# A change to a kernel

A Trainium2 kernel in Tile for eight cores. Each change is traced through the code before it is run; then its result is given, and at the end why.

## The inputs

From the reference program:

~~~python
kernel_name = 'mk_flamingo_gated_d1_seqx_r8_1472a2'
~~~

The reference program's inputs, by name, type and shape, before any split over the cores:

~~~text
x: bfloat16 [4, 256, 256]
ctx_2048: bfloat16 [4, 1601, 256]
g_xattn: bfloat16 [1]
g_ffn: bfloat16 [1]
L0_xattn_Wq: bfloat16 [256, 256]
L0_xattn_bq: bfloat16 [256]
L0_xattn_Wkv: bfloat16 [256, 512]
L0_xattn_bkv: bfloat16 [512]
L0_xattn_Wp: bfloat16 [256, 256]
L0_xattn_bp: bfloat16 [256]
L0_ffn_router_w: bfloat16 [64, 256]
L0_ffn_gate_up_proj: bfloat16 [64, 128, 256]
L0_ffn_down_proj: bfloat16 [64, 256, 64]
L0_ffn_shared_gate_w: bfloat16 [64, 256]
L0_ffn_shared_up_w: bfloat16 [64, 256]
L0_ffn_shared_down_w: bfloat16 [256, 64]
L0_ffn_shared_expert_gate_w: bfloat16 [1, 256]
~~~

## The kernel

This version passes the check below.

~~~python
import math
import concourse.bass as bass
import concourse.tile as tile
from concourse import mybir
f32 = mybir.dt.float32
bf16 = mybir.dt.bfloat16
f16 = mybir.dt.float16
ALU = mybir.AluOpType
ACT = mybir.ActivationFunctionType
AX = mybir.AxisListType
PSUM = bass.MemoryType.PSUM
RG = [list(range(8))]
NCH = 51
QB = 256
NQB = 4
MAGIC = 12582912.0
LN255 = math.log(255.0)
PAD = -30000.0
LEAD = 15
BETA = 0.0
AXES = ("core_a", "core_b", "hbm")
def input_shard_spec():
    return {
        "L0_ffn_gate_up_proj": (AXES, None, None),
        "L0_ffn_down_proj": (AXES, None, None),
    }
def kernel(tc, ins, outs):
    nc = tc.nc
    ET = mybir.EngineType
    from contextlib import ExitStack
    with ExitStack() as es:
        cp = es.enter_context(tc.tile_pool(name="const", bufs=1))
        wk = es.enter_context(tc.tile_pool(name="work", bufs=2))
        pp = es.enter_context(tc.tile_pool(name="ps", bufs=1, space=PSUM))
        with tc.manual_schedule(engines={ET.PE, ET.Activation, ET.DVE, ET.Pool}):
            body(tc, nc, ins, outs, cp, wk, pp, es)
def body(tc, nc, ins, outs, cp, wk, pp, es):
    from contextlib import ExitStack
    pro = ExitStack()
    pr = pro.enter_context(tc.tile_pool(name="pro", bufs=1))
    tail_pool = []
    out = outs[0][:, :, :].flatten_outer_dims()
    x = ins["x"][:, :, :].flatten_outer_dims()
    ctx = ins["ctx_2048"][:, :, :].flatten_outer_dims()
    def ps2(shape=(128, 1024), dt=f32):
        return pp.tile(list(shape), dt, tag="mx", name="mx", bufs=2)
    def ps1(shape=(128, 512), dt=f32):
        return pp.tile(list(shape), dt, tag="st", name="st", bufs=3)
    def psa(shape=(128, 512), dt=f32):
        return pp.tile(list(shape), dt, tag="acc", name="acc", bufs=1)
    pid = nc.sync.partition_id()
    wqkv = pr.tile([128, 2, 768], bf16, name="wqkv")
    nc.scalar.dma_start(out=wqkv[:, :, 256:768], in_=ins["L0_xattn_Wkv"][:, :].rearrange("(k p) n -> p k n", p=128))
    bkv = pr.tile([128, 512], bf16, name="bkv")
    nc.vector.memset(bkv[:], 0.0)
    nc.scalar.dma_start(out=bkv[0:1, :], in_=ins["L0_xattn_bkv"][:].unsqueeze(0))
    nc.scalar.dma_start(out=wqkv[:, :, 0:256], in_=ins["L0_xattn_Wq"][:, :].rearrange("(k p) n -> p k n", p=128))
    bqb = pr.tile([128, 256], bf16, name="bqb")
    nc.scalar.dma_start(out=bqb[:], in_=ins["L0_xattn_bq"][:].unsqueeze(0).to_broadcast([128, 256]))
    xt = pr.tile([128, 256], bf16, name="xt")
    nc.sync.dma_start(out=xt[:], in_=x[bass.ds(pid * 128, 128), :])
    cxl = pr.tile([128, 7, 256], bf16, tag="c35", name="cxl", bufs=2)
    cmain = ctx[0:6144, :].rearrange("(i r) f -> r i f", i=6)
    nc.sync.dma_start(out=cxl[:, 6, :], in_=ctx[bass.ds(pid * 19 + 6143, 128), :])
    nc.sync.dma_start(out=cxl[:, 0:2, :], in_=cmain[bass.ds(pid * 128, 128), 0:2, :])
    nc.sync.dma_start(out=cxl[:, 2:6, :], in_=cmain[bass.ds(pid * 128, 128), 2:6, :])
    gts = cp.tile([128, 2, 1], bf16, name="gts")
    nc.sync.dma_start(out=gts[:, 0, :], in_=ins["g_xattn"][:].unsqueeze(0).to_broadcast([128, 1]))
    nc.sync.dma_start(out=gts[:, 1, :], in_=ins["g_ffn"][:].unsqueeze(0).to_broadcast([128, 1]))
    gun = pr.tile([128, 8, 256], bf16, name="gun")
    nc.sync.dma_start(out=gun[:], in_=ins["L0_ffn_gate_up_proj"][:, :, :].rearrange("e n f -> n e f"))
    dn = pr.tile([128, 2, 8, 64], bf16, name="dn")
    for k in range(2):
        nc.sync.dma_start(out=dn[:, k], in_=ins["L0_ffn_down_proj"][:, k * 128:(k + 1) * 128, :].rearrange("e p i -> p e i"))
    wp = cp.tile([32, 8, 256], bf16, name="wp")
    nc.sync.dma_start(out=wp[:], in_=ins["L0_xattn_Wp"][:, :].rearrange("(r p) f -> p r f", p=32))
    bp = cp.tile([1, 256], bf16, name="bp")
    nc.sync.dma_start(out=bp[:], in_=ins["L0_xattn_bp"][:].unsqueeze(0))
    rwn = cp.tile([65, 256], bf16, name="rwn")
    nc.sync.dma_start(out=rwn[0:64, :], in_=ins["L0_ffn_router_w"][:, :])
    nc.sync.dma_start(out=rwn[64:65, :], in_=ins["L0_ffn_shared_expert_gate_w"][:, :])
    sgun = cp.tile([128, 256], bf16, name="sgun")
    nc.sync.dma_start(out=sgun[0:64, :], in_=ins["L0_ffn_shared_gate_w"][:, :])
    nc.sync.dma_start(out=sgun[64:128, :], in_=ins["L0_ffn_shared_up_w"][:, :])
    sdn = cp.tile([128, 2, 64], bf16, name="sdn")
    nc.sync.dma_start(out=sdn[:], in_=ins["L0_ffn_shared_down_w"][:, :].rearrange("(k p) i -> p k i", p=128))
    xm = cp.tile([128, NQB, 256], bf16, name="xm")
    xmv = x.rearrange("(q s) f -> s q f", q=NQB)
    for j in range(4):
        nc.sync.dma_start(out=xm[32 * j:32 * j + 32], in_=xmv[bass.ds(pid * 32, 32), :, :])
    identf = cp.tile([128, 128], f32, name="identf")
    nc.gpsimd.memset(identf[:], 1.0)
    nc.gpsimd.affine_select(out=identf[:], in_=identf[:], compare_op=ALU.is_equal, fill=0.0, base=0, pattern=[[-1, 128]], channel_multiplier=1)
    identb = cp.tile([128, 128], bf16, name="identb")
    nc.gpsimd.tensor_copy(identb[:], identf[:])
    identh = cp.tile([128, 128], f16, name="identh")
    nc.gpsimd.tensor_copy(identh[:], identf[:])
    onesb = cp.tile([128, 128], bf16, name="onesb")
    nc.gpsimd.memset(onesb[:], 1.0)
    chalf = cp.tile([128, 1], f32, name="chalf")
    nc.gpsimd.memset(chalf[:], -0.5)
    cmagic = cp.tile([128, 1], f32, name="cmagic")
    nc.gpsimd.memset(cmagic[:], MAGIC)
    cnmagic = cp.tile([128, 1], f32, name="cnmagic")
    nc.gpsimd.memset(cnmagic[:], -MAGIC)
    onesf = cp.tile([1, 2], f32, name="onesf")
    nc.gpsimd.memset(onesf[:], 1.0)
    onesh = cp.tile([128, 32], f16, name="onesh")
    nc.gpsimd.memset(onesh[:], 1.0)
    c1024 = cp.tile([128, 128], f16, name="c1024")
    nc.gpsimd.memset(c1024[:], 1024.0)
    qaug = cp.tile([128, 8, 2, 4, 32], f16, name="qaug")
    kaug = pr.tile([128, 2, NCH, 32], f16, name="kaug")
    padm = cp.tile([128, 2], f32, name="padm")
    def late_constants():
        nc.gpsimd.memset(qaug[:], 0.0)
        nc.gpsimd.memset(qaug[:, :, :, :, 18:19], 1.0)
        nc.gpsimd.memset(kaug[:], 0.0)
        nc.gpsimd.memset(kaug[:, :, :, 16:18], 1.0)
        nc.gpsimd.memset(padm[:], 0.0)
        nc.gpsimd.affine_select(out=padm[:, 0:1], in_=padm[:, 0:1], compare_op=ALU.is_ge, fill=PAD, base=-1, pattern=[[0, 1]], channel_multiplier=1)
        nc.gpsimd.affine_select(out=padm[:, 1:2], in_=padm[:, 1:2], compare_op=ALU.is_ge, fill=PAD, base=-14, pattern=[[0, 1]], channel_multiplier=1)
        nc.gpsimd.affine_select(out=padm[:, 1:2], in_=padm[:, 1:2], compare_op=ALU.is_ge, fill=PAD, base=18, pattern=[[0, 1]], channel_multiplier=-1)
        for h in range(2):
            nc.gpsimd.tensor_copy(kaug[:, h, 48, 18:19], padm[:, 0:1])
            nc.gpsimd.tensor_copy(kaug[:, h, 50, 18:19], padm[:, 1:2])
    sel = cp.tile([128, 2, 18], f32, name="sel")
    sel4 = cp.tile([128, 32], bf16, name="sel4")
    selA = cp.tile([128, 2, 32], f32, name="selA")
    selS = cp.tile([128, 32], f32, name="selS")
    gmask = cp.tile([128, 4, 16], f32, name="gmask")
    corrT = cp.tile([32, 2], f32, name="corrT")
    def selectors():
        nc.gpsimd.memset(sel[:], 0.0)
        nc.gpsimd.memset(selA[:], 0.0)
        nc.gpsimd.memset(selS[:], 0.0)
        nc.gpsimd.memset(gmask[:], 0.0)
        for j in range(2):
            nc.gpsimd.memset(selS[64 + 32 * j:65 + 32 * j, :], 1.0)
        for j in range(4):
            rows = slice(32 * j, 32 * j + 32)
            for h in range(2):
                if j < 2:
                    nc.gpsimd.tensor_copy(sel[rows, h, 0:16], identf[rows, 32 * j + 16 * h:32 * j + 16 * h + 16])
                else:
                    nc.gpsimd.tensor_copy(sel[rows, h, 14 + j:15 + j], identf[rows, 32 * j:32 * j + 1])
            nc.gpsimd.tensor_copy(sel4[rows, :], identf[rows, 32 * j:32 * j + 32])
    ksend = pr.tile([128, 8, 8, 32], f16, tag="c4", name="ksend", bufs=2)
    vsend = pr.tile([128, 8, 7, 32], f32, name="vsend")
    xT = pr.tile([128, 2, 128], bf16, name="xT")
    cxT = pr.tile([128, 7, 2, 128], bf16, tag="c35", name="cxT", bufs=2)
    s6 = cp.tile([128, 6], f32, name="s6")
    mv = cp.tile([128, 2], f32, name="mv")
    ve = cp.tile([128, 1], f32, name="ve")
    rs4 = cp.tile([128, 1], f32, name="rs4")
    bq4 = pr.tile([128, 256], f32, name="bq4")
    def ctx_tr(c0, c1, eng):
        pt = ps1((128, 4, 2, 128), bf16)
        for c in range(c0, c1):
            for k in range(2):
                nc.tensor.transpose(pt[:, c - c0, k, :], cxl[:, c, k * 128:(k + 1) * 128], identb[:])
        f = nc.scalar.copy if eng == 0 else nc.vector.tensor_copy
        f(cxT[:, c0:c1], pt[:, 0:c1 - c0])
    def kv_proj(dst, c):
        nc.tensor.matmul(dst, lhsT=onesb[:], rhs=bkv[:], start=True, stop=False)
        for k in range(2):
            nc.tensor.matmul(dst, lhsT=cxT[:, c, k, :], rhs=wqkv[:, k, 256:768], start=False, stop=(k == 1))
    def quant(dst, src, g0, n):
        sh = [128, n, 16]
        sc = pr.tile(sh, f32, name=f"qs{n}", bufs=2)
        rc = pr.tile(sh, f32, name=f"qr{n}", bufs=2)
        t1 = pr.tile(sh + [16], f32, name=f"qt{n}", bufs=2)
        s4 = src.rearrange("p n (g d) -> p n g d", d=16)
        nc.vector.tensor_reduce(out=sc[:], in_=s4, axis=AX.X, op=ALU.max, apply_absolute_value=True)
        nc.vector.tensor_scalar(out=sc[:], in0=sc[:], scalar1=1.0 / 127.0, scalar2=1e-8, op0=ALU.mult, op1=ALU.max)
        nc.vector.reciprocal(rc[:], sc[:])
        nc.vector.tensor_tensor(out=t1[:], in0=s4, in1=rc[:].unsqueeze(3).to_broadcast(sh + [16]), op=ALU.mult)
        fl = t1[:].rearrange("p n g d -> p (n g d)")
        nc.scalar.activation(fl, fl, ACT.Identity, bias=cmagic[:])
        yield
        nc.vector.tensor_scalar(out=fl, in0=fl, scalar1=MAGIC - 127.0, scalar2=MAGIC + 127.0, op0=ALU.max, op1=ALU.min)
        for i in range(n):
            nc.vector.scalar_tensor_tensor(
                out=ksend[:, :, g0 + i, :].rearrange("p s (h d) -> p s h d", h=2),
                in0=t1[:, i].rearrange("p (s h) d -> p s h d", h=2), scalar=-MAGIC,
                in1=sc[:, i].rearrange("p (s h) -> p s h", h=2).unsqueeze(3).to_broadcast([128, 8, 2, 16]),
                op0=ALU.add, op1=ALU.mult)
        yield
    nc.vector.bn_stats(s6[:], xt[:])
    nc.vector.bn_aggr(mv[:], s6[:])
    nc.vector.tensor_scalar(out=ve[:], in0=mv[:, 1:2], scalar1=1e-5, scalar2=None, op0=ALU.add)
    nc.gpsimd.tensor_tensor(out=rs4[:], in0=ve[:], in1=chalf[:], op=ALU.pow)
    nc.gpsimd.tensor_scalar(out=rs4[:], in0=rs4[:], scalar1=-0.25, scalar2=0.0, op0=ALU.mult, op1=ALU.add)
    nc.gpsimd.tensor_scalar(out=bq4[:], in0=bqb[:], scalar1=0.25, scalar2=0.0, op0=ALU.mult, op1=ALU.add)
    late_constants()
    def kvpair(cs):
        t = ps2((128, 2, 512))
        for n, c in enumerate(cs):
            kv_proj(t[:, n, :], c)
        return t
    def vout(t, n, c):
        nc.scalar.copy(vsend[:, :, c, :], t[:, n, 256:512].rearrange("p (s m) -> p s m", s=8))
    pt = ps1((128, 4, 2, 128), bf16)
    for k in range(2):
        nc.tensor.transpose(pt[:, 1, k, :], xt[:, k * 128:(k + 1) * 128], identb[:])
    for k in range(2):
        nc.tensor.transpose(pt[:, 0, k, :], cxl[:, 6, k * 128:(k + 1) * 128], identb[:])
    nc.scalar.copy(xT[:], pt[:, 1])
    nc.scalar.copy(cxT[:, 6], pt[:, 0])
    ctx_tr(0, 2, 0)
    ctx_tr(2, 6, 1)
    pcs = psa()
    for k in range(2):
        nc.tensor.matmul(pcs[:, 0:256], lhsT=onesb[:], rhs=wqkv[:, k, 0:256], start=(k == 0), stop=(k == 1))
    csb = pr.tile([128, 256], f32, name="csb")
    nc.scalar.copy(csb[:], pcs[:, 0:256])
    tD = ps2((128, 2, 512))
    for k in range(2):
        nc.tensor.matmul(tD[:, 1, 0:256], lhsT=xT[:, k, :], rhs=wqkv[:, k, 0:256], start=(k == 0), stop=(k == 1))
    kv_proj(tD[:, 0, :], 6)
    kq = pr.tile([128, 2, 256], f32, name="kq")
    nc.vector.scalar_tensor_tensor(out=kq[:, 1, :], in0=csb[:], scalar=mv[:, 0:1], in1=tD[:, 1, 0:256], op0=ALU.mult, op1=ALU.subtract)
    nc.vector.scalar_tensor_tensor(out=kq[:, 1, :], in0=kq[:, 1, :], scalar=rs4[:], in1=bq4[:], op0=ALU.mult, op1=ALU.add)
    nc.scalar.copy(kq[:, 0, :], tD[:, 0, 0:256])
    vout(tD, 0, 6)
    qD = quant(None, kq[:], 6, 2)
    tA = kvpair((0, 1))
    next(qD)
    qA = quant(None, tA[:, :, 0:256], 0, 2)
    next(qA)
    next(qD)
    vout(tA, 0, 0)
    vout(tA, 1, 1)
    tB = kvpair((2, 3))
    qB = quant(None, tB[:, :, 0:256], 2, 2)
    next(qB)
    next(qA)
    vout(tB, 0, 2)
    vout(tB, 1, 3)
    tC = kvpair((4, 5))
    qC = quant(None, tC[:, :, 0:256], 4, 2)
    next(qC)
    next(qB)
    next(qC)
    vout(tC, 0, 4)
    vout(tC, 1, 5)
    recvk = pr.tile([128, 8, 256], f16, tag="c4", name="recvk", bufs=2)
    recvv = pr.tile([128, 8, 224], f32, name="recvv")
    with tc.collective(replica_groups=RG, shared_outs=[recvk[:]], sems=1) as cc:
        inc = cc.remote_dma_broadcast_einops(recvk[:], ksend[:].rearrange("p s c n -> p (s c n)"), remote_sem=cc.sems[0], rearrange="R p (S t) -> S p R t")
        cc.wait_inc(cc.sems[0], inc, acquire=[recvk[:]])
    with tc.collective(replica_groups=RG, shared_outs=[recvv[:]], sems=1) as cc:
        inc = cc.remote_dma_broadcast_einops(recvv[:], vsend[:].rearrange("p s c n -> p (s c n)"), remote_sem=cc.sems[0], rearrange="R p (S t) -> S p R t")
        cc.wait_inc(cc.sems[0], inc, acquire=[recvv[:]])
    selectors()
    rk = recvk[:].rearrange("p r (c h d) -> p r c h d", c=8, h=2)
    KT = [cp.tile([128, 1920], f16, name=f"KT{h}") for h in range(2)]
    QT1 = [cp.tile([128, 1024], f16, name=f"QT1_{h}") for h in range(2)]
    QT2 = [cp.tile([128, 1024], f16, name=f"QT2_{h}") for h in range(2)]
    def k_copy(h, eng, i0, i1):
        for i in range(i0, i1):
            eng(kaug[:, h, 8 * i:8 * i + 8, 0:16], rk[:, :, i, h, :])
    def k_rest(h, eng):
        for c, r in ((48, 0), (49, 7), (50, 6)):
            eng(kaug[:, h, c, 0:16], rk[:, r, 6, h, :])
    def k_tr(h, b, eng):
        pt = ps1((128, 4, 128), f16)
        for i in range(4):
            c = (b * 4 + i) * 4
            nc.tensor.transpose(pt[:, i, :], kaug[:, h, c:c + 4, :].rearrange("p c n -> p (c n)"), identh[:])
        eng(KT[h][:, b * 512:(b + 1) * 512], pt[:].rearrange("p i n -> p (i n)"))
    def k_tr_rest(h, eng):
        pt = ps1((32, 3, 128), f16)
        for i in range(3):
            nc.tensor.transpose(pt[:, i, :], kaug[:, h, 48 + i, :], identh[:])
        eng(KT[h][0:32, 1536:1920], pt[:].rearrange("p i n -> p (i n)"))
    def q_copy(h, eng):
        for rep in range(4):
            eng(qaug[:, :, h, rep, 0:16], rk[:, :, 7, h, :])
    def qtr(dst, t, h):
        nc.tensor.transpose(dst, qaug[:, t, h, :, :].rearrange("p r c -> p (r c)"), identh[:])
    def q_tr(h, t0, n, eng):
        pt = ps1((128, 512), f16)
        for t in range(n):
            qtr(pt[:, t * 128:(t + 1) * 128], t0 + t, h)
        eng(QT1[h][:, t0 * 128:(t0 + n) * 128], pt[:, 0:n * 128])
    V, S, G = nc.vector.tensor_copy, nc.scalar.copy, nc.gpsimd.tensor_copy
    q_copy(0, V)
    k_copy(0, V, 0, 6)
    k_rest(0, S)
    q_tr(0, 0, 2, S)
    k_tr(0, 0, V)
    k_tr(0, 1, S)
    k_tr(0, 2, S)
    k_tr_rest(0, S)
    q_copy(1, S)
    k_copy(1, G, 0, 6)
    k_rest(1, G)
    pmax = cp.tile([128, 2, 8, 8], f32, name="pmax")
    nm = cp.tile([128, 2, 8], f32, name="nm")
    vi = cp.tile([128, NCH, 32], f16, name="vi")
    svb = cp.tile([128, 32], f32, name="svb")
    corr = cp.tile([128, 32], f32, name="corr")
    units = [(qb, h) for qb in range(NQB) for h in range(2)]
    def p1_steps(qb, h):
        lt = lambda j, t: QT1[h][32 * j:32 * j + 32, t * 128:(t + 1) * 128]
        kt = lambda j, a, b: KT[h][32 * j:32 * j + 32, a:b]
        def full(t, g):
            def f():
                two = ps2()
                j0, blk = 2 * (g % 2), g // 2
                for q in range(2):
                    nc.tensor.matmul(two[:, q * 512:(q + 1) * 512], lhsT=lt(j0 + q, t), rhs=kt(j0 + q, blk * 512, (blk + 1) * 512), start=True, stop=True)
                nc.vector.tensor_reduce(out=pmax[:, h, t, g:g + 1], in_=two[:], axis=AX.X, op=ALU.max)
            return f
        def rest():
            two = ps2((128, 2, 512))
            ts = slice(2 * qb, 2 * qb + 2)
            for i in range(2):
                nc.tensor.matmul(two[:, i, 0:275], lhsT=lt(0, 2 * qb + i), rhs=kt(0, 1536, 1811), start=True, stop=True)
            nc.vector.tensor_reduce(out=pmax[:, h, ts, 6], in_=two[:, :, 0:275], axis=AX.X, op=ALU.max)
            nc.vector.tensor_reduce(out=nm[:, h, ts], in_=pmax[:, h, ts, 0:7], axis=AX.X, op=ALU.max, negate=True)
            nb4 = nm[:, h, ts].unsqueeze(2).to_broadcast([128, 2, 4])
            nc.vector.tensor_scalar(out=qaug[:, ts, h, :, 16], in0=nb4, scalar1=LN255, scalar2=None, op0=ALU.add)
            nc.vector.scalar_tensor_tensor(out=qaug[:, ts, h, :, 17], in0=nb4, scalar=LN255, in1=qaug[:, ts, h, :, 16], op0=ALU.add, op1=ALU.subtract)
        return [full(2 * qb + g // 6, g % 6) for g in range(12)] + [rest]
    def qt2(qb, h):
        pt = ps1((128, 256), f16)
        for t2 in range(2):
            qtr(pt[:, t2 * 128:(t2 + 1) * 128], 2 * qb + t2, h)
        nc.scalar.copy(QT2[h][:, qb * QB:(qb + 1) * QB], pt[:])
    lo = [(((0, 2 * b), (0, 2 * b + 1)), ((1, 2 * b), (1, 2 * b + 1))) for b in range(6)]
    hi = [(((2, 2 * b), (2, 2 * b + 1)), ((3, 2 * b), (3, 2 * b + 1))) for b in range(6)]
    last = (((0, 12), (0, 13)), ((0, 14),))
    cid = lambda j, i: 4 * i + j if i < 12 else 36 + i
    accS = {}
    orecvs = {}
    ust = {}
    def st_fill(u, k, prs):
        qb, h = units[u]
        d = ust[(u, k)] = {"chunks": [cid(j, i) for pr in prs for (j, i) in pr]}
        n = len(d["chunks"]) * 256
        E = d["E"] = wk.tile([128, 1024], f16, name="E", bufs=5)
        off = 0
        dsts = []
        for pr in prs:
            dst = ps1()
            for q, (j, i) in enumerate(pr):
                nc.tensor.matmul(dst[:, q * 256:(q + 1) * 256], lhsT=KT[h][32 * j:32 * j + 32, i * 128:(i + 1) * 128], rhs=QT2[h][32 * j:32 * j + 32, qb * QB:(qb + 1) * QB], start=True, stop=True)
            m = len(pr) * 256
            nc.scalar.activation(E[:, off:off + m], dst[:, 0:m], ACT.Exp)
            off += m
        R = d["R"] = wk.tile([128, 1024], f16, name="R", bufs=4)
        nc.gpsimd.tensor_scalar(out=R[:, 0:n], in0=E[:, 0:n], scalar1=1.0, scalar2=1024.0, op0=ALU.mult, op1=ALU.add)
    def accmm(u, k):
        if u not in accS:
            accS[u] = [psa(), None]
        acc = accS[u][0]
        d = ust[(u, k)]
        n = len(d["chunks"])
        def av(q):
            g = q % 2
            nc.tensor.matmul(acc[32 * g:32 * g + 32, 0:256], lhsT=vi[:, d["chunks"][q], :], rhs=d["R"][:, q * 256:(q + 1) * 256], start=(k == 0 and q < 2), stop=True, skip_group_check=True)
        def sm(q):
            g = 3 if q == 3 else 2
            nc.tensor.matmul(acc[32 * g:32 * g + 32, 0:256], lhsT=onesh[:], rhs=d["E"][:, q * 256:(q + 1) * 256], start=(k == 0 and q in (0, 3)), stop=True, skip_group_check=True)
        for f, q in ((sm, 0), (av, 0), (av, 1), (sm, 1), (av, 2), (av, 3), (sm, 2), (sm, 3)):
            if q < n:
                f(q)
    def acc_out(u):
        a = wk.tile([128, 256], f32, name=f"accS{units[u][1]}", bufs=2)
        nc.scalar.copy(a[:], accS[u][0][:, 0:256])
        accS[u][1] = a
    def exchange(qb, src):
        orecv = wk.tile([32, 8, 32], bf16, name="orecv", bufs=4)
        with tc.collective(replica_groups=RG, shared_outs=[orecv[:]], sems=1) as cc:
            inc = cc.remote_dma_broadcast_einops(orecv[:], src[:], remote_sem=cc.sems[0], rearrange="R p (S t) -> S p R t")
            cc.wait_inc(cc.sems[0], inc, acquire=[orecv[:]])
        orecvs[qb] = orecv
    def finish(qb):
        po = ps1((128, 4, 18))
        for t in range(2):
            for h in range(2):
                nc.tensor.matmul(po[:, 2 * t + h, :], lhsT=accS[2 * qb + h][1][:, t * 128:(t + 1) * 128], rhs=sel[:, h, :], start=True, stop=True)
        r4 = wk.tile([128, 4, 1], f32, name="r4")
        nc.vector.tensor_reduce(out=r4[:, :, 0], in_=po[:, :, 16:18], axis=AX.X, op=ALU.add)
        nc.vector.reciprocal(r4[:], r4[:])
        nc.vector.tensor_scalar(out=r4[:], in0=r4[:], scalar1=1e-8, scalar2=None, op0=ALU.max)
        pn = wk.tile([128, 2, 32], f32, name="pn")
        pg = pn[:].rearrange("p t (h d) -> p (t h) d", h=2)
        nc.vector.tensor_tensor(out=pg.rearrange("p (t h) d -> p t h d", h=2), in0=po[:, :, 0:16].rearrange("p (t h) d -> p t h d", h=2), in1=corr[:].rearrange("p (h d) -> p h d", h=2).unsqueeze(1).to_broadcast([128, 2, 2, 16]), op=ALU.subtract)
        nc.vector.tensor_tensor(out=pg, in0=pg, in1=r4[:].to_broadcast([128, 4, 16]), op=ALU.mult)
        yield
        pt = ps1()
        for t in range(2):
            nc.tensor.transpose(pt[0:32, t * 128:(t + 1) * 128], pn[:, t, :], identf[:])
        pay = wk.tile([32, 256], bf16, name="pay", bufs=4)
        nc.scalar.copy(pay[:], pt[0:32, 0:256])
        yield
        yield
        yield
        exchange(qb, pay)
    tg = cp.tile([128, 2], f32, name="tg")
    hg = cp.tile([128, 1], f32, name="hg")
    wsend = pr.tile([128, 3072], bf16, name="wsend")
    wall = cp.tile([128, 8, 3072], bf16, name="wall")
    rwT = cp.tile([128, 2, 65], f32, name="rwT")
    sgT = cp.tile([128, 2, 128], bf16, name="sgT")
    sdT = cp.tile([64, 256], bf16, name="sdT")
    vfl = recvv[:].rearrange("p r n -> p (r n)")
    def v_scale():
        vm = cp.tile([128, 32], f32, name="vm")
        nc.vector.tensor_reduce(out=vm[:], in_=vfl.rearrange("p (c n) -> p n c", n=32), axis=AX.X, op=ALU.max, apply_absolute_value=True)
        yield
        yield
        pv = ps1()
        nc.tensor.transpose(pv[0:32, 0:128], vm[:], identf[:])
        vmx = cp.tile([32, 1], f32, name="vmx")
        nc.vector.tensor_reduce(out=vmx[:], in_=pv[0:32, 0:128], axis=AX.X, op=ALU.max)
        vmb = cp.tile([32, 128], f32, name="vmb")
        nc.vector.tensor_scalar(out=vmb[:], in0=identf[0:32, :], scalar1=0.0, scalar2=vmx[:], op0=ALU.mult, op1=ALU.add)
        yield
        pv2 = ps1()
        nc.tensor.matmul(pv2[:, 0:32], lhsT=vmb[:], rhs=identf[0:32, 0:32], start=True, stop=True)
        nc.vector.tensor_scalar(out=svb[:], in0=pv2[:, 0:32], scalar1=1.0 / 127.0, scalar2=1e-8, op0=ALU.mult, op1=ALU.max)
        rvb = cp.tile([128, 32], f32, name="rvb")
        nc.vector.reciprocal(rvb[:], svb[:])
        nc.gpsimd.tensor_tensor(out=vfl.rearrange("p (c n) -> p c n", n=32), in0=vfl.rearrange("p (c n) -> p c n", n=32), in1=rvb[:].unsqueeze(1).to_broadcast([128, 56, 32]), op=ALU.mult)
        yield
        yield
        yield
        yield
        nc.scalar.activation(vfl, vfl, ACT.Identity, bias=cmagic[:])
        vq = pr.tile([128, 8, 7, 32], f16, tag="c35", name="vq", bufs=2)
        vqf = vq[:].rearrange("p r c n -> p (r c n)")
        nc.scalar.activation(vqf, vfl, ACT.Identity, bias=cnmagic[:])
        yield
        yield
        yield
        for i in range(6):
            nc.vector.tensor_scalar(out=vi[:, 8 * i:8 * i + 8, :], in0=vq[:, :, i, :], scalar1=-127.0, scalar2=127.0, op0=ALU.max, op1=ALU.min)
        for c, r in ((48, 0), (49, 7), (50, 6)):
            nc.vector.tensor_scalar(out=vi[:, c, :], in0=vq[:, r, 6, :], scalar1=-127.0, scalar2=127.0, op0=ALU.max, op1=ALU.min)
        yield
        pv = ps1()
        for c in range(NCH):
            nc.tensor.matmul(pv[:, 0:32], lhsT=c1024[:], rhs=vi[:, c, :], start=(c == 0), stop=(c == NCH - 1))
        nc.vector.tensor_tensor(out=corr[:], in0=pv[:, 0:32], in1=svb[:], op=ALU.mult)
        nc.vector.tensor_tensor(out=sel[:, :, 0:16], in0=sel[:, :, 0:16], in1=svb[:].rearrange("p (h d) -> p h d", h=2), op=ALU.mult)
        yield
        pc = ps1()
        nc.tensor.matmul(pc[0:32, 0:2], lhsT=corr[0:1, :], rhs=onesf[:], start=True, stop=True)
        nc.vector.tensor_reduce(out=corrT[:], in_=identf[0:32, 0:32].rearrange("p (h c) -> p h c", h=2), axis=AX.X, op=ALU.add)
        nc.vector.tensor_tensor(out=corrT[:], in0=corrT[:], in1=pc[0:32, 0:2], op=ALU.mult)
        for h in range(2):
            nc.gpsimd.tensor_copy(selA[:, h, 16 * h:16 * h + 16], sel[:, h, 0:16])
    def w_gu(k):
        pt = ps1((128, 8, 128), bf16)
        for e in range(8):
            nc.tensor.transpose(pt[:, e, :], gun[:, e, k * 128:(k + 1) * 128], identb[:])
        for gu in range(2):
            nc.scalar.copy(wsend[:, gu * 1024 + k * 512:gu * 1024 + (k + 1) * 512].rearrange("p (e i) -> p e i", e=8), pt[:, :, gu * 64:(gu + 1) * 64])
    def w_dn():
        pt = ps1((128, 4, 2, 128), bf16)
        for p in range(4):
            for k in range(2):
                nc.tensor.transpose(pt[:, p, k, :], dn[:, k, 2 * p:2 * p + 2, :].rearrange("p e i -> p (e i)"), identb[:])
        nc.scalar.copy(wsend[:, 2048:3072], pt[:].rearrange("p q k n -> p (q k n)"))
    def w_gather():
        with tc.collective(replica_groups=RG, shared_outs=[wall[:]], sems=1) as cc:
            inc = cc.remote_dma_broadcast_einops(wall[:], wsend[:], remote_sem=cc.sems[0], repeat="R p f -> S p R f")
            cc.wait_inc(cc.sems[0], inc, acquire=[wall[:]])
    def w_small():
        pt = ps1((128, 1024), bf16)
        for k in range(2):
            nc.tensor.transpose(pt[:, k * 66:k * 66 + 65], rwn[:, k * 128:(k + 1) * 128], identb[0:65, 0:65])
            nc.tensor.transpose(pt[:, 256 + k * 128:256 + (k + 1) * 128], sgun[:, k * 128:(k + 1) * 128], identb[:])
            nc.tensor.transpose(pt[0:64, 512 + k * 128:512 + (k + 1) * 128], sdn[:, k, :], identb[:])
        nc.scalar.copy(rwT[:], pt[:, 0:132].rearrange("p (k n) -> p k n", k=2)[:, :, 0:65])
        nc.scalar.copy(sgT[:].rearrange("p k n -> p (k n)"), pt[:, 256:512])
        nc.scalar.copy(sdT[:], pt[0:64, 512:768])
        nc.scalar.activation(tg[:].unsqueeze(2), gts[:], ACT.Tanh)
        nc.scalar.mul(hg[:], tg[:, 1:2], 0.5)
        for j in range(4):
            rows = slice(32 * j, 32 * j + 32)
            nc.gpsimd.tensor_copy(gmask[rows, j, :], hg[rows, :].to_broadcast([32, 16]))
    class Buf:
        def __init__(self, tag):
            self.tag, self.owner, self.users = tag, None, []
    class Op:
        pass
    ops = []
    hist = {t: [] for t in ("mx", "st", "acc", "E", "R", "tb", "th")}
    nbuf = {"mx": 2, "st": 3, "acc": 1, "E": 5, "R": 4, "tb": 4, "th": 3}
    def op(engs, fn, deps=(), alloc=(), use=()):
        o = Op()
        o.engs, o.fn, o.alloc, o.end, o.eng, o.bonus = engs, fn, list(alloc), None, None, 0.0
        o.deps = [d for d in deps if d is not None] + [b.owner for b in use if b.owner is not None]
        for b in alloc:
            b.owner = o
            b.users.append(o)
        for b in use:
            b.users.append(o)
        ops.append(o)
        return o
    def run_ops():
        path = {}
        for o in reversed(ops):
            path[o] = max(path.get(o, 0.0), o.bonus) + min(o.engs.values())
            for d in o.deps:
                path[d] = max(path.get(d, 0.0), path[o] + 0.2)
        left = list(ops)
        free = {}
        def start(o):
            t = {e: free.get(e, 0.0) for e in o.engs}
            before = list(o.deps)
            n = {}
            for b in o.alloc:
                i = len(hist[b.tag]) + n.get(b.tag, 0) - nbuf[b.tag]
                n[b.tag] = n.get(b.tag, 0) + 1
                if i >= 0:
                    if i >= len(hist[b.tag]):
                        return None
                    before += hist[b.tag][i].users
            for d in before:
                if d.end is None:
                    return None
                for e in t:
                    t[e] = max(t[e], d.end + (0.08 if e == d.eng else 0.2))
            return t
        while left:
            cand = []
            for o in left:
                t = start(o)
                if t is not None:
                    e = min(t, key=lambda e: t[e] + o.engs[e])
                    cand.append((t[e], o, e))
            good = [c for c in cand if not any(a[2] == c[2] and path[a[1]] > path[c[1]] + 1.0 and a[0] < c[0] + BETA * c[1].engs[c[2]] for a in cand)]
            t0 = min(c[0] for c in good)
            t, o, e = max((c for c in good if c[0] <= t0 + 0.1), key=lambda c: path[c[1]])
            for b in o.alloc:
                hist[b.tag].append(b)
            o.eng, o.end = e, t + o.engs[e]
            free[e] = o.end
            left.remove(o)
            if o.fn is not None:
                o.fn(e)
    copier = {"S": nc.scalar.copy, "V": nc.vector.tensor_copy}
    elementwise = {"V": nc.vector, "G": nc.gpsimd}
    yo3 = cp.tile([96, 256], bf16, name="yo3")
    def tail_ops(qb, arrived):
        T = {}
        def tt(shape, dt, name):
            if name not in T:
                T[name] = tail_pool[0].tile(shape, dt, name=name, bufs=4)
            return T[name]
        tb = Buf("tb")
        tth = Buf("th")
        small, tag = (ps1, "st") if qb == 3 else (ps2, "mx")
        def out_proj(hf):
            def f(e):
                orecv = orecvs[qb]
                if hf == 0:
                    po = T["po"] = small()
                    nc.tensor.matmul(po[:, 0:256], lhsT=onesb[0:1, :], rhs=bp[:], start=True, stop=False, skip_group_check=True)
                po = T["po"]
                for r in range(4 * hf, 4 * hf + 4):
                    for j in range(4):
                        nc.tensor.matmul(po[32 * j:32 * j + 32, 0:256], lhsT=orecv[:, r, :], rhs=wp[:, r, :], start=False, stop=(r == 7), skip_group_check=True)
            return f
        def x1_stats(e):
            x1 = tt([128, 256], f32, "x1")
            nc.vector.scalar_tensor_tensor(out=x1[:], in0=T["po"][:, 0:256], scalar=tg[:, 0:1], in1=xm[:, qb, :], op0=ALU.mult, op1=ALU.add)
            s6 = tt([128, 6], f32, "ts6")
            nc.vector.bn_stats(s6[:], x1[:])
            m2 = tt([128, 2], f32, "tm2")
            nc.vector.bn_aggr(m2[:], s6[:])
            r2 = tt([128, 1], f32, "tr2")
            nc.vector.tensor_scalar(out=r2[:], in0=m2[:, 1:2], scalar1=1e-5, scalar2=None, op0=ALU.add)
        def rstd(e):
            nc.gpsimd.tensor_tensor(out=T["tr2"][:], in0=T["tr2"][:], in1=chalf[:], op=ALU.pow)
        def norm(e):
            hh = tt([128, 256], f32, "hh")
            nc.vector.tensor_scalar(out=hh[:], in0=T["x1"][:], scalar1=T["tm2"][:, 0:1], scalar2=T["tr2"][:], op0=ALU.subtract, op1=ALU.mult)
        def h_tr(e):
            ph = T["ph"] = small()
            for k in range(2):
                nc.tensor.transpose(ph[:, k * 128:(k + 1) * 128], T["hh"][:, k * 128:(k + 1) * 128], identf[:])
        def h_b(e):
            hTb = tt([128, 2, 128], bf16, "hTb")
            copier[e](hTb[:].rearrange("p k n -> p (k n)"), T["ph"][:, 0:256])
        def h_f(e):
            hT = tt([128, 2, 128], f32, "hT")
            copier[e](hT[:].rearrange("p k n -> p (k n)"), T["ph"][:, 0:256])
        def logits(e):
            pl = T["pl"] = small()
            for k in range(2):
                nc.tensor.matmul(pl[:, 0:65], lhsT=T["hT"][:, k, :], rhs=rwT[:, k, :], start=(k == 0), stop=(k == 1))
            for k in range(2):
                nc.tensor.matmul(pl[:, 128:256], lhsT=T["hTb"][:, k, :], rhs=sgT[:, k, :], start=(k == 0), stop=(k == 1))
        def lg_copy(e):
            lg = tt([128, 256], f32, "lg")
            copier[e](lg[:, 0:65], T["pl"][:, 0:65])
            copier[e](lg[:, 128:256], T["pl"][:, 128:256])
        def top8(e):
            lg = T["lg"]
            t8 = tt([128, 8], f32, "t8")
            nc.vector.max(t8[:], lg[:, 0:64])
            nmx = tt([128, 1], f32, "nmx")
            nc.vector.tensor_scalar(out=nmx[:], in0=t8[:, 0:1], scalar1=-1.0, scalar2=None, op0=ALU.mult)
            lr = tt([128, 64], f32, "lr")
            nc.vector.match_replace(lr[:], t8[:], lg[:, 0:64], -1e30)
        def exps(e):
            lg = T["lg"]
            ea = tt([128, 64], f32, "ea")
            eb = tt([128, 64], f32, "eb")
            nc.scalar.activation(ea[:], lg[:, 0:64], ACT.Exp, bias=T["nmx"][:])
            nc.scalar.activation(eb[:], T["lr"][:], ACT.Exp, bias=T["nmx"][:])
        def shared_tanh(e):
            lg = T["lg"]
            sg = tt([128, 1], f32, "sg")
            ths = tt([128, 64], f32, "ths")
            nc.scalar.activation(sg[:], lg[:, 64:65], ACT.Tanh, scale=0.5)
            nc.scalar.activation(ths[:], lg[:, 128:192], ACT.Tanh, scale=0.5)
        def weights(e):
            cm = tt([128, 64], f32, "cm")
            cs = tt([128, 1], f32, "cs")
            nc.vector.scalar_tensor_tensor(out=cm[:], in0=T["ea"][:], scalar=1.0, in1=T["eb"][:], op0=ALU.mult, op1=ALU.subtract, accum_out=cs[:])
            nc.vector.reciprocal(cs[:], cs[:])
            nc.vector.scalar_tensor_tensor(out=cm[:], in0=cm[:], scalar=cs[:], in1=gmask[:].rearrange("p j e -> p (j e)"), op0=ALU.mult, op1=ALU.mult)
            cw = tt([128, 16], f32, "cw")
            nc.vector.tensor_reduce(out=cw[:], in_=cm[:].rearrange("p (j e) -> p e j", j=4), axis=AX.X, op=ALU.add)
        def shared(e):
            lg, sg, ths = T["lg"], T["sg"], T["ths"]
            nc.gpsimd.tensor_scalar(out=sg[:], in0=sg[:], scalar1=0.5, scalar2=0.5, op0=ALU.mult, op1=ALU.add)
            nc.gpsimd.tensor_tensor(out=sg[:], in0=sg[:], in1=hg[:], op=ALU.mult)
        def shared2(e):
            lg, sg, ths = T["lg"], T["sg"], T["ths"]
            nc.vector.scalar_tensor_tensor(out=ths[:], in0=ths[:], scalar=1.0, in1=lg[:, 128:192], op0=ALU.add, op1=ALU.mult)
            acts = tt([128, 64], bf16, "acts")
            nc.vector.scalar_tensor_tensor(out=acts[:], in0=ths[:], scalar=sg[:], in1=lg[:, 192:256], op0=ALU.mult, op1=ALU.mult)
        def gate_up(par, gu, k):
            def f(e):
                if gu == 0 and k == 0:
                    T["gu", par] = ps2((128, 2, 512))
                t = T["gu", par]
                w0 = gu * 1024 + k * 512
                for j in range(4):
                    nc.tensor.matmul(t[32 * j:32 * j + 32, gu, :], lhsT=T["hTb"][:, k, 0:32], rhs=wall[:, 2 * j + par, w0:w0 + 512], start=(k == 0), stop=(k == 1), skip_group_check=True)
            return f
        def tanh(par):
            def f(e):
                if par == 0 or "th" not in T:
                    T["th"] = tail_pool[0].tile([128, 2, 512], f32, name="th", bufs=3)
                nc.scalar.activation(T["th"][:, par, :], T["gu", par][:, 0, :], ACT.Tanh, scale=0.5)
            return f
        def gated(par, st):
            def f(e):
                t, th = T["gu", par], T["th"]
                if st == 0:
                    nc.vector.scalar_tensor_tensor(out=th[:, par, :], in0=th[:, par, :], scalar=1.0, in1=t[:, 0, :], op0=ALU.add, op1=ALU.mult)
                else:
                    nc.vector.tensor_tensor(out=th[:, par, :], in0=th[:, par, :], in1=t[:, 1, :], op=ALU.mult)
            return f
        def weigh(qt):
            def f(e):
                act = tt([128, 1024], bf16, "act")
                elementwise[e].tensor_tensor(out=act[:, qt * 256:(qt + 1) * 256].rearrange("p (e i) -> p e i", e=4), in0=T["th"][:, qt // 2, qt % 2 * 256:qt % 2 * 256 + 256].rearrange("p (e i) -> p e i", e=4), in1=T["cw"][:, qt * 4:qt * 4 + 4].unsqueeze(2).to_broadcast([128, 4, 64]), op=ALU.mult)
            return f
        def act_tr(hf):
            def f(e):
                pa = T["pa", hf] = small((128, 1024), bf16)
                for b in range(4):
                    nc.tensor.transpose(pa[:, b * 128:(b + 1) * 128], T["act"][:, (hf * 4 + b) * 128:(hf * 4 + b + 1) * 128], identb[:])
                if hf == 1:
                    nc.tensor.transpose(pa[0:64, 512:640], T["acts"][:], identb[:])
            return f
        def a_copy(hf):
            def f(e):
                aT = tt([128, 8, 128], bf16, "aT")
                copier[e](aT[:].rearrange("p b n -> p (b n)")[:, hf * 512:(hf + 1) * 512], T["pa", hf][:, 0:512])
            return f
        def as_copy(e):
            asT = tt([64, 128], bf16, "asT")
            copier[e](asT[:], T["pa", 1][0:64, 512:640])
        def down(hf):
            def f(e):
                if hf == 0:
                    T["y"] = small()
                y = T["y"]
                for b in range(4 * hf, 4 * hf + 4):
                    for j in range(4):
                        w0 = 2048 + (b % 4) * 256
                        nc.tensor.matmul(y[32 * j:32 * j + 32, 0:256], lhsT=T["aT"][:, b, 32 * j:32 * j + 32], rhs=wall[:, 2 * j + b // 4, w0:w0 + 256], start=(b == 0), stop=(b == 7), skip_group_check=True)
                if hf == 1:
                    nc.tensor.matmul(y[0:32, 0:256], lhsT=T["asT"][:, 0:32], rhs=sdT[:], start=False, stop=True, skip_group_check=True)
            return f
        def y_copy(e):
            ysb = tt([128, 256], bf16, "ysb")
            copier[e](ysb[:], T["y"][:, 0:256])
        c0 = 32 * (qb % 3)
        def y_sum(e):
            T["pf"] = small()
            nc.tensor.matmul(T["pf"][c0:c0 + 32, 0:256], lhsT=sel4[:], rhs=T["ysb"][:], start=True, stop=True)
        def y_out(e):
            dst = yo3[c0:c0 + 32, :] if qb < 3 else tt([32, 256], bf16, "yo")[:]
            nc.vector.tensor_tensor(out=dst, in0=T["pf"][c0:c0 + 32, 0:256], in1=T["x1"][c0:c0 + 32, :], op=ALU.add)
        b_po, b_ph, b_pl, b_a0, b_a1, b_y, b_f = [Buf(tag) for _ in range(7)]
        b_g0, b_g1 = Buf("mx"), Buf("mx")
        first = len(ops)
        op({"T": 0.55}, out_proj(0), [arrived], [tb, b_po])
        o = op({"T": 0.45}, out_proj(1), [], [], [b_po])
        o = op({"V": 1.25}, x1_stats, [o], [], [b_po])
        o = op({"G": 0.5}, rstd, [o])
        o = op({"V": 0.33}, norm, [o])
        o = op({"T": 0.4}, h_tr, [o], [b_ph])
        hb = op({"S": 0.27, "V": 0.33}, h_b, [], [], [b_ph])
        hf = op({"V": 0.33, "S": 0.27}, h_f, [], [], [b_ph])
        op({"T": 0.8}, logits, [hb, hf], [b_pl])
        lgc = op({"S": 0.28, "V": 0.4}, lg_copy, [], [], [b_pl])
        t8 = op({"V": 0.45}, top8, [lgc])
        ex = op({"S": 0.5}, exps, [t8])
        w = op({"V": 0.7}, weights, [ex])
        ws, th = [], None
        for par, b in enumerate((b_g0, b_g1)):
            m = None
            for gu in range(2):
                for k in range(2):
                    m = op({"T": 0.44}, gate_up(par, gu, k), [hb, m], [] if m else [b], [b] if m else [])
                if gu == 0:
                    th = op({"S": 0.48}, tanh(par), [m, th], [] if par else [tth], [b, tth] if par else [b])
            g = op({"V": 0.62}, gated(par, 0), [th], [], [b, tth])
            g = op({"V": 0.62}, gated(par, 1), [g, m], [], [b])
            ws += [op({"V": 0.33, "G": 0.52}, weigh(2 * par + q), [g, w], [], [tth]) for q in range(2)]
        sht = op({"S": 0.25}, shared_tanh, [lgc])
        sh = op({"G": 0.35}, shared, [sht])
        sh = op({"V": 0.4}, shared2, [sh, sht])
        op({"T": 0.3}, act_tr(0), ws[0:2], [b_a0])
        c_0 = op({"S": 0.48, "V": 0.34}, a_copy(0), [], [], [b_a0])
        op({"T": 0.4}, act_tr(1), ws[2:4] + [sh], [b_a1])
        c_1 = op({"S": 0.48, "V": 0.34}, a_copy(1), [], [], [b_a1])
        c_2 = op({"S": 0.16, "V": 0.16}, as_copy, [], [], [b_a1])
        d0 = op({"T": 0.5}, down(0), [c_0], [b_y])
        d1 = op({"T": 0.6}, down(1), [c_1, c_2, d0], [], [b_y])
        yc = op({"S": 0.27, "V": 0.33}, y_copy, [d1], [], [b_y])
        op({"T": 0.12}, y_sum, [yc], [b_f], [tb])
        o = op({"V": 0.34}, y_out, [], [], [b_f, tb])
        for a in ops[first:]:
            a.bonus = (6.0, 0.0, 0.0, 50.0)[qb]
        return o, T, ops[first]
    def gather(src, dst, stores):
        def f(e):
            every = tail_pool[0].tile(list(dst), bf16, name=f"every{len(stores)}")
            with tc.collective(replica_groups=RG, shared_outs=[every[:]], sems=1) as cc:
                inc = cc.remote_dma_broadcast_einops(every[:], src(), remote_sem=cc.sems[0], repeat="R p f -> S p R f")
                cc.wait_inc(cc.sems[0], inc, acquire=[every[:]])
            for qb, p0 in stores:
                nc.sync.dma_start(out=out[qb * QB:(qb + 1) * QB, :].rearrange("(r p) f -> p r f", p=32), in_=every[p0:p0 + 32])
        return f
    def last_finish():
        F = {}
        def mm(h):
            def f(e):
                po = F["po", h] = ps1((32, 2, 256))
                a = accS[6 + h][1]
                nc.tensor.matmul(po[:, 1, :], lhsT=selS[:], rhs=a[:], start=True, stop=True, skip_group_check=True)
                nc.tensor.matmul(po[:, 0, :], lhsT=selA[:, h, :], rhs=a[:], start=True, stop=True, skip_group_check=True)
            return f
        def rec(h):
            def f(e):
                fr = tail_pool[0].tile([32, 2, 256], f32, name="fr", bufs=2)
                r, F["n", h] = fr[:, 0, :], fr[:, 1, :]
                F["r", h] = r
                nc.vector.reciprocal(r, F["po", h][:, 1, :])
                nc.vector.tensor_scalar(out=r, in0=r, scalar1=1e-8, scalar2=None, op0=ALU.max)
            return f
        def nrm(h):
            def f(e):
                nc.vector.scalar_tensor_tensor(out=F["n", h], in0=F["po", h][:, 0, :], scalar=corrT[:, h:h + 1], in1=F["r", h], op0=ALU.subtract, op1=ALU.mult)
            return f
        def add(e):
            F["pay"] = wk.tile([32, 256], bf16, name="pay", bufs=4)
            nc.vector.tensor_tensor(out=F["pay"][:], in0=F["n", 0], in1=F["n", 1], op=ALU.add)
        def exch(e):
            exchange(3, F["pay"])
        return mm, rec, nrm, add, exch
    def endgame(s0):
        accop, prev = {}, None
        Eb, Rb = {}, {}
        for s in range(s0 - 3, s0):
            Eb[s], Rb[s] = Buf("E"), Buf("R")
            hist["E"].append(Eb[s])
            hist["R"].append(Rb[s])
        accb = {6: Buf("acc"), 7: Buf("acc")}
        hist["acc"].append(accb[6])
        Rop = {}
        state = {}
        def acc_op(s, prev):
            u, k = divmod(s, 13)
            al = [accb[7]] if u == 7 and k == 0 else []
            us = [accb[6]] if u == 6 else [accb[7]]
            us = [] if al else us
            return op({"T": 0.56}, lambda e: accmm(u, k), [prev, Rop.get(s)], al, us + [Eb[s], Rb[s]])
        def out_op(u, prev):
            return op({"S": 0.27}, lambda e: acc_out(u), [prev], [], [accb[u]])
        def qt_op():
            b = Buf("st")
            def a(e):
                pt = state["pt"] = ps1((128, 256), f16)
                for t2 in range(2):
                    qtr(pt[:, t2 * 128:(t2 + 1) * 128], 6 + t2, 1)
            def c(e):
                copier[e](QT2[1][:, 3 * QB:4 * QB], state["pt"][:])
            first = op({"V": 1.4}, None)
            op({"T": 0.3}, a, [first], [b])
            return op({"S": 0.27, "V": 0.33}, c, [], [], [b])
        def step(s, prs, q):
            u, k = divmod(s, 13)
            qb, h = units[u]
            d = ust[(u, k)] = {"chunks": [cid(j, i) for pr in prs for (j, i) in pr]}
            n = len(d["chunks"]) * 256
            bs = [Buf("st") for _ in prs]
            Eb[s], Rb[s] = Buf("E"), Buf("R")
            d["ps"] = []
            def st(x):
                def f(e):
                    dst = ps1()
                    d["ps"].append(dst)
                    for qq, (j, i) in enumerate(prs[x]):
                        nc.tensor.matmul(dst[:, qq * 256:(qq + 1) * 256], lhsT=KT[h][32 * j:32 * j + 32, i * 128:(i + 1) * 128], rhs=QT2[h][32 * j:32 * j + 32, qb * QB:(qb + 1) * QB], start=True, stop=True)
                return f
            def ex(x):
                def f(e):
                    if x == 0:
                        d["E"] = wk.tile([128, 1024], f16, name="E", bufs=5)
                    m = len(prs[x]) * 256
                    nc.scalar.activation(d["E"][:, x * 512:x * 512 + m], d["ps"][x][:, 0:m], ACT.Exp)
                return f
            def rnd(e):
                R = d["R"] = wk.tile([128, 1024], f16, name="R", bufs=4)
                elementwise[e].tensor_scalar(out=R[:, 0:n], in0=d["E"][:, 0:n], scalar1=1.0, scalar2=1024.0, op0=ALU.mult, op1=ALU.add)
            for x in range(2):
                op({"T": 0.14}, st(x), [q, bs[0].owner], [bs[x]])
            e0 = op({"S": 0.49}, ex(0), [], [Eb[s]], [bs[0]])
            e1 = op({"S": 0.49}, ex(1), [e0], [], [bs[1], Eb[s]])
            Rop[s] = op({"G": 1.03, "V": 0.5}, rnd, [e1], [Rb[s]], [Eb[s]])
        q7 = None
        los, his = cur
        for s in range(s0, NS):
            u, k = divmod(s, 13)
            if k == 0:
                los, his = list(lo), list(hi)
                q7 = qt_op()
            prs = last if k == 12 else (None, None)
            if k < 12:
                a = (his if len(his) >= len(los) else los)
                prs = a.pop(0)
            step(s, prs, q7 if u == 7 else None)
        mm, rec, nrm, add, exch = last_finish()
        fin = []
        for s in range(s0 - 3, NS):
            prev = acc_op(s, prev)
            if s % 13 == 12:
                u = s // 13
                h = u - 6
                o = out_op(u, prev)
                b = Buf("st")
                o = op({"T": 0.9}, mm(h), [o], [b])
                r = op({"V": 0.75}, rec(h), [], [], [b])
                fin.append(op({"V": 0.4}, nrm(h), [r], [], [b]))
        o = op({"V": 0.3}, add, fin)
        o = op({"G": 1.0}, exch, [o])
        a2a = op({"N": 1.4}, None, [o])
        t3, T3, f3 = tail_ops(3, a2a)
        ts = [tail_ops(qb, f3 if qb == 9 else None)[0] for qb in range(3)]
        o = op({"G": 1.0}, gather(lambda: yo3[:], (96, 8, 256), [(0, 0), (1, 32), (2, 64)]), ts + [a2a])
        g = op({"G": 1.0}, gather(lambda: T3["yo"][:], (32, 8, 256), [(3, 0)]), [t3])
        op({"N": 4.0}, None, [g]).bonus = 50.0
        pro.close()
        tail_pool.append(es.enter_context(tc.tile_pool(name="tail", bufs=1)))
        run_ops()
    p1 = []
    for u, (qb, h) in enumerate(units):
        sts = p1_steps(qb, h)
        p1 += [(f, u if k == 12 else None) for k, f in enumerate(sts)]
    ready = {}
    def run_p1(i):
        if i < len(p1):
            p1[i][0]()
            if p1[i][1] is not None:
                ready[p1[i][1]] = i
    jobs = []
    def run_jobs():
        for g in list(jobs):
            if next(g, 1) == 1:
                jobs.remove(g)
    def seq(*fs):
        for f in fs:
            f()
            yield
    jobs.append(v_scale())
    jobs.append(seq(
        lambda: q_tr(1, 0, 2, S), lambda: k_tr(1, 0, S), lambda: k_tr(1, 1, S), lambda: (k_tr(1, 2, S), k_tr_rest(1, S)),
        lambda: q_tr(0, 2, 3, S), lambda: q_tr(1, 2, 3, S), lambda: q_tr(0, 5, 3, S), lambda: q_tr(1, 5, 3, S),
        lambda: w_gu(0), lambda: w_gu(1), w_dn, w_gather, w_small))
    for i in range(LEAD):
        run_p1(i)
        run_jobs()
        if 0 in ready and ready[0] == i - 1:
            qt2(*units[0])
    NS = 13 * 8
    s0 = NS - LEAD
    cur = None
    for s in range(s0):
        i = s + LEAD
        u, k = divmod(s, 13)
        for w in ready:
            if w > 0 and ready[w] == i - 2:
                qt2(*units[w])
        if k == 0:
            los, his = list(lo), list(hi)
        if k == 12:
            prs = last
        else:
            want = his if (i % 13) % 2 == 0 else los
            prs = (want or his or los).pop(0)
        st_fill(u, k, prs)
        run_p1(i)
        if s >= 3:
            u3, k3 = divmod(s - 3, 13)
            accmm(u3, k3)
            if k3 == 12:
                acc_out(u3)
                if u3 % 2 == 1:
                    jobs.append(finish(u3 // 2))
        run_jobs()
    cur = (los, his)
    while jobs:
        run_jobs()
    endgame(s0)
~~~

## The check

Each version is built for the chip and then run in the instruction-level simulator with its race detector on. The run must end, and the outputs must be finite and agree with the reference within bounds. A version can fail by a data race, a semaphore race, a deadlock, NaN or inf, wrong values, a read of memory that it has not written, or a refusal by the build. The simulator fills memory that was never written with NaN and refuses most reads of bytes that still belong to an earlier tile. Tile gives a tile its slot at its first write; tiles of one tag take their slots in the order in which the code first writes them, while other ready work may be reordered; a deadlock over slots is found when the kernel is built.

## Change 1, to the kernel above

~~~diff
--- before.py
+++ after.py
@@ -18,6 +18,7 @@
 PAD = -30000.0
 LEAD = 15
 BETA = 0.0
+FILL = 0.7
 AXES = ("core_a", "core_b", "hbm")
 def input_shard_spec():
     return {
@@ -540,6 +541,9 @@
             t, o, e = max((c for c in good if c[0] <= t0 + 0.1), key=lambda c: path[c[1]])
             for b in o.alloc:
                 hist[b.tag].append(b)
+            if e == "T":
+                for _ in range(int(min(t - free.get(e, 0.0), 2.5) * FILL / 0.107)):
+                    nc.tensor.matmul(accS[max(accS)][0][:, 256:512], lhsT=onesb[:], rhs=wall[:, 0, 0:256], start=True, stop=True, skip_group_check=True)
             o.eng, o.end = e, t + o.engs[e]
             free[e] = o.end
             left.remove(o)
@@ -821,14 +825,13 @@
             n = len(d["chunks"]) * 256
             bs = [Buf("st") for _ in prs]
             Eb[s], Rb[s] = Buf("E"), Buf("R")
-            d["ps"] = []
-            def st(x):
-                def f(e):
-                    dst = ps1()
-                    d["ps"].append(dst)
-                    for qq, (j, i) in enumerate(prs[x]):
-                        nc.tensor.matmul(dst[:, qq * 256:(qq + 1) * 256], lhsT=KT[h][32 * j:32 * j + 32, i * 128:(i + 1) * 128], rhs=QT2[h][32 * j:32 * j + 32, qb * QB:(qb + 1) * QB], start=True, stop=True)
-                return f
+            def st(e):
+                d["ps"] = [ps1() for _ in prs]
+                for qq in range(2):
+                    for pr, dst in zip(prs, d["ps"]):
+                        if qq < len(pr):
+                            j, i = pr[qq]
+                            nc.tensor.matmul(dst[:, qq * 256:(qq + 1) * 256], lhsT=KT[h][32 * j:32 * j + 32, i * 128:(i + 1) * 128], rhs=QT2[h][32 * j:32 * j + 32, qb * QB:(qb + 1) * QB], start=True, stop=True)
             def ex(x):
                 def f(e):
                     if x == 0:
@@ -839,8 +842,7 @@
             def rnd(e):
                 R = d["R"] = wk.tile([128, 1024], f16, name="R", bufs=4)
                 elementwise[e].tensor_scalar(out=R[:, 0:n], in0=d["E"][:, 0:n], scalar1=1.0, scalar2=1024.0, op0=ALU.mult, op1=ALU.add)
-            for x in range(2):
-                op({"T": 0.14}, st(x), [q, bs[0].owner], [bs[x]])
+            op({"T": 0.28}, st, [q], bs)
             e0 = op({"S": 0.49}, ex(0), [], [Eb[s]], [bs[0]])
             e1 = op({"S": 0.49}, ex(1), [e0], [], [bs[1], Eb[s]])
             Rop[s] = op({"G": 1.03, "V": 0.5}, rnd, [e1], [Rb[s]], [Eb[s]])
~~~

### Trace

Step 1. The diff, in order.
- Hunk 1 adds `FILL = 0.7`, a plain constant.
- Hunk 2 sits in `run_ops`. Before an op chosen for "T" it emits int(min(gap, 2.5) * 0.7 / 0.107) matmuls. Each writes columns 256:512 of `accS[max(accS)][0]`, the single-slot "acc" PSUM tile, from `onesb` and `wall[:, 0, 0:256]`.
- Hunk 3 replaces two `st(x)` closures with one `st` that takes two "st" tiles and alternates its matmuls between them.
- Hunk 4 makes one op of 0.28 that allocates both `Buf("st")`, in place of two ops of 0.14.

Step 2. Hunk 4 and slots. `nbuf["st"]` is 3. For step 89, `len(hist["st"])` is 0, so the indices are -3 and -2 and nothing blocks. For step 90, if nothing else has taken an "st" buffer, the length is 2, the indices are -1 and 0, and the users of buffer 0 are `st` and `ex(0)` of step 89. For step 91 the length is at least 4 and the indices reach ended `ex` ops. Can the second index ever reach `len(hist)` and return None for ever? With n = 1 it is len - 2, always below len. Steps 89 and 90 belong to u = 6 and do not wait on `q7`; steps 91 to 103 wait on `qt_op`, whose first op is only a V timer. No circular wait appears.

Step 3. Hunk 3 and addressing. For a `hi` step, `prs` is ((2,2b),(2,2b+1)),((3,2b),(3,2b+1)). The writes go ps[0] columns 0:256, ps[1] columns 0:256, ps[0] 256:512, ps[1] 256:512. Tiles get slots at first write, so ps[0] comes first, as in `bs`. Each tile is [128, 512] f32 = 2048 bytes, one bank. Within a bank both matmuls use the same j, hence the same row tile; row tiles 2 and 3 go to different banks, so the row-tile collision is avoided. For `last`, the second pair has one entry, and `if qq < len(pr)` skips the missing one; `ex(1)` reads only `m = 256` columns. In each bank the second start clears bits of the first half, yet nothing accumulates there, and data stay. `d["ps"]` is set in `st`, before `ex` through the owner dependency. This hunk holds.

Step 4. Hunk 2, operands. `onesb` is [128,128] bf16, memset early. `wall` is filled by `w_gather` in the jobs, which all drain in `while jobs: run_jobs()` before `endgame`, and `wait_inc` acquires it. The output is [128,256] f32 in one bank. `accS` holds keys 0 to 6 when `run_ops` starts: s0 = 104 - 15 = 89, and the main loop's last `accmm` is s - 3 = 85 = 6*13 + 7, so u = 6, k = 7 has been done. `max(accS)` is 6. All operands are legal and written.

Step 5. Hunk 2, slot and order. Can a filler reach tile 6 after tile 7 takes the slot? `accmm(7, 0)` sets `accS[7]` inside its `fn`, after any filler emitted just ahead of it; from then on max is 7. `acc_out(u)` reads columns 0:256 on ScalarE while a filler writes 256:512 of that bank. Tile serializes same-bank accesses of two engines within one tensor, so no collision is left unordered. Fillers depend only on instructions emitted earlier, so the order closes no cycle.

Step 6. Hunk 2, the written bits. Is the filler harmless because columns 256:512 are never read? It has `start=True` and writes all 128 partitions. The Trainium skill's PSUM page states that a first matmul clears the written bits of the whole 2 KiB bank over every quadrant it writes, whichever columns it covers, while leaving the data. The accumulator's live sums are in columns 0:256 of the same bank in all four quadrants: `av` in g = 0 and 1, `sm` in g = 2 and 3. Their matmuls use start only when `k == 0`. Thus for k = 8, `av` with q = 0 has start False; after a filler its bits are clear, so it overwrites and the sum of chunks k = 0..7 is lost. `skip_group_check=True` silences the group check.

Step 7. Does a filler fall inside an open group? A gap of 0.153 gives int(1.0) = 1 matmul. Same-engine spacing in `acc_op` is only 0.08, giving 0, so real stalls are needed. The endgame runs accs 86..103: five trips of u = 6 with k = 8..12, then all thirteen of u = 7. Per step T needs 0.28 + 0.56 = 0.84, while S needs 0.98 plus two 0.08 spacings, so S sets the pace. Tail ops of qb 0 to 2 may fill T, but each soon stalls: `out_proj` needs an "mx" buffer, of which there are two, and `x1_stats`, `rstd`, `norm` cost 1.25 + 0.5 + 0.33 plus transfers before `h_tr`. Over about 18 accumulator ops that no gap of 0.153 occurs is very unlikely, though the whole schedule was not computed.

Step 8. Would losing earlier chunks cancel, since numerator and denominator quadrants are cleared together? `R` carries +1024 per key, and `corr` / `corrT` subtract 1024 times the sum of `vi` over all 51 chunks. With chunks lost the offset no longer cancels, leaving 1024 times the missing sums over the remaining denominator. The result stays finite but far off. It enters through `tg[:, 0:1]`; a zero `g_xattn` would hide it, and the drawn inputs are not printed.

Step 9. Weighing. The merged `st` op, slots, operands and ordering hold. The fault is the filler's start flag in the accumulator's own bank, which clears the bits of sums still open for u = 6 or u = 7. Nothing raises an error on that; the numerators and denominators for qb = 3 come out partial against a full correction. The forecast is finite wrong values, with the remaining doubt on gap placement and on a gate that might be zero.

Verdict before the run: it gives wrong values (chance of passing: 6 in 100).

### Result

The version produced NaN or inf.

~~~text
concourse.bass_interp.WorkerFailure: Worker process crashed during simulation: 1 (exit code 1), 2 (exit code 1), 6 (exit code 1), 7 (exit code 1)
Worker 1 raised bass_rust.NonfiniteError: fr_3408 has 32 nonfinite elements, 0.390625%
(The other workers' errors are in this exception's `raised`, and on stderr.)
~~~

## Trying a fix

Step 6 found it: fillers clear the written bits of open sums. In `rec`, `fr_3408`'s 32 nonfinite elements, 0.390625% of 8192, fit one query across 32 partitions: likely a cut denominator of zero, inverted to inf. Fillers need `start=False`, over columns each tile wrote before its sums.

~~~diff
--- before.py
+++ after.py
@@ -357,4 +357,6 @@
         if u not in accS:
             accS[u] = [psa(), None]
+            if u >= 6:
+                nc.tensor.matmul(accS[u][0][:, 256:512], lhsT=onesb[:], rhs=wall[:, 0, 0:256], start=True, stop=True, skip_group_check=True)
         acc = accS[u][0]
         d = ust[(u, k)]
@@ -544,5 +546,5 @@
             if e == "T":
                 for _ in range(int(min(t - free.get(e, 0.0), 2.5) * FILL / 0.107)):
-                    nc.tensor.matmul(accS[max(accS)][0][:, 256:512], lhsT=onesb[:], rhs=wall[:, 0, 0:256], start=True, stop=True, skip_group_check=True)
+                    nc.tensor.matmul(accS[max(accS)][0][:, 256:512], lhsT=onesb[:], rhs=wall[:, 0, 0:256], start=False, stop=True, skip_group_check=True)
             o.eng, o.end = e, t + o.engs[e]
             free[e] = o.end
~~~

With `start=False` a filler clears no bits, so columns 0:256 keep accumulating. The seed comes before the starts of k = 0, which clear all four quadrants; the first filler then overwrites and later ones add finite values nobody reads. No tile or bank is added. The remaining risk is a fault in the tail that the early stop hid, or a nonfinite denominator with another origin; the sums explain the message well. Chance of passing: 86 in 100.

The patched version passed the check.

The run confirms that the failure goes once fillers clear no bits; it does not show that a denominator was zero, or that the seed is needed, and the patched version was not run on a chip. "over columns each tile wrote before its sums" is false as a need: the `k == 0` starts clear every quadrant anyway, so by the rule of the written bits `start=False` alone should suffice. The patch cures the fault, keeps every filler and adds two matmuls.

## Why change 1 failed

The Trainium skill's PSUM page decides the case: on trn2 a matmul with its first flag clears the written bits of the whole 2 KiB bank on each quadrant that it writes, and a later matmul without the flag overwrites where the bit is clear. Before the change, the only such matmuls in the "acc" bank while it held the sums were those of `k == 0`, which open each quadrant's sum. A chip would be harmed too: the page measured partial sums overwritten with no error raised.

The trace in hindsight. Step 8 went wrong: "The result stays finite but far off." It followed the numerator's 1024 offset and assumed a nonzero denominator. `E` is f16, holding exp of scores shifted by the row maximum plus `LN255`. The maximum guarantees a nonzero sum only if its chunk is kept, and step 6 had just shown chunks being lost. In `rec`, `reciprocal` precedes the `max` with 1e-8, so no floor guards a zero sum. Those lines made inf an open outcome before the run. Nor would a zero `g_xattn` have hidden it: `fr` is written before `tg` is applied.

Steps 6 and 7 found the cause correctly. Two statements in step 7 are false. S is charged too much: 0.08 is charged on a dependency, and only `e0` to `e1` within a step has one on S, so S alone needs 0.98 plus 0.08, or 1.06. Nor does S set the pace: with three `st` buffers the merged `st` of a step waits for `ex(0)` of the step before, so a step takes at least 0.49 + 0.2 + 0.28 + 0.2, or 1.17. The conclusion about stalls stands. For k = 12 step 6 also omits that there are three chunks, so `sm(3)` does not run and quadrant 3 keeps its old data, with cleared bits if a filler came just before.

To carry over. When a matmul with `start=True` is added to a PSUM bank and writes quadrants holding an open sum, treat that sum as lost even if the columns differ. Then follow a partial denominator to its reciprocal and check whether a floor comes before it, since underflowed f16 terms can leave exactly zero.
